# A change to a kernel

A Trainium2 kernel in Tile for eight cores. Each change is traced through the code before it is run; then its result is given, and at the end why.

## The inputs

From the reference program:

~~~python
kernel_name = 'mk_hybrid_d1_jaxref_r8_13b4f2'
~~~

The reference program's inputs, by name, type and shape, before any split over the cores:

~~~text
L0_attn_a_x: bfloat16 [2, 1024, 128]
L0_attn_a_norm_w: bfloat16 [4, 128]
L0_attn_a_W_in: bfloat16 [4, 512, 128]
L0_attn_a_conv_w: bfloat16 [4, 256, 4]
L0_attn_a_conv_b: bfloat16 [4, 256]
L0_attn_a_W_x: bfloat16 [4, 96, 256]
L0_attn_a_W_dt: bfloat16 [4, 256, 64]
L0_attn_a_b_dt: bfloat16 [4, 256]
L0_attn_a_A_log: bfloat16 [4, 256, 16]
L0_attn_a_D: bfloat16 [4, 256]
L0_attn_a_W_out: bfloat16 [4, 128, 256]
L0_attn_b_wq: bfloat16 [128, 128]
L0_attn_b_wk: bfloat16 [128, 128]
L0_attn_b_wv: bfloat16 [128, 128]
L0_attn_b_wo: bfloat16 [128, 128]
L0_attn_b_rf: bfloat16 [32, 8]
L0_ffn_w_router: bfloat16 [128, 8]
L0_ffn_w1: bfloat16 [8, 128, 512]
L0_ffn_b1: bfloat16 [8, 512]
L0_ffn_w2: bfloat16 [8, 512, 128]
L0_ffn_b2: bfloat16 [8, 128]
~~~

## The kernel

This version passes the check below.

~~~python
import math
import numpy as np
import ml_dtypes
import concourse.tile as tile
import concourse.bass as bass
from concourse import mybir
from concourse.libnrt import PhysicalAddress, get_dma_mask_from_physical, logical_to_physical_core_id
F = mybir.dt.float32
FR = mybir.dt.float32r
BF = mybir.dt.bfloat16
A = mybir.ActivationFunctionType
O = mybir.AluOpType
AX = mybir.AxisListType
NL = 4
T = 256
MAN = {mybir.EngineType.DVE, mybir.EngineType.Activation, mybir.EngineType.Pool, mybir.EngineType.PE}
FILL, FILL_H = 2, 5
FILL_A, FILL_B, FILL_C = 6, 3, 10
NE = 4
def input_shard_spec():
    return {"L0_attn_a_x": ("core_a", ("core_b", "hbm"), None)}
def _peer(arm, rank):
    phys = logical_to_physical_core_id(arm.logical - arm.logical % 8 + rank, 0)
    pa = PhysicalAddress.from_phys(phys)
    m = get_dma_mask_from_physical(arm.pa.phys, phys)
    eng = [e for e in range(16) if m >> e & 1]
    return pa.pnc, pa.rid, eng
def kernel(tc, ins, outs):
    nc = tc.nc
    V, G, S, PE = nc.vector, nc.gpsimd, nc.scalar, nc.tensor
    I = {k.replace("L0_", ""): v[tuple(slice(None) for _ in v.shape)] for k, v in ins.items()}
    cst = tc.alloc_tile_pool(name="cst", bufs=1)
    wk = tc.alloc_tile_pool(name="wk", bufs=2)
    st = tc.alloc_tile_pool(name="st", bufs=4)
    ps = tc.alloc_tile_pool(name="ps", bufs=1, space=bass.MemoryType.PSUM)
    def C(shape, dt, name):
        return cst.tile(shape, dt, name=name)
    def W(shape, dt, name, bufs=None, tag=None):
        return wk.tile(shape, dt, name=name, **({"bufs": bufs} if bufs else {}), **({"tag": tag} if tag else {}))
    def bank(dt=F, shape=(128, 512), tag="d", bufs=3):
        return ps.tile(list(shape), dt, name="ps_" + tag, tag=tag, bufs=bufs)
    pf = bank(tag="fill", bufs=1)
    halo = [C([128, 3], F, f"halo{l}") for l in range(NL)]
    hlast = [C([128, 3], F, f"hlast{l}") for l in range(NL)]
    hin = [C([128, 4], F, f"hin{i}") for i in range(NL * 8)]
    hend = [C([128, 4], F, f"hend{i}") for i in range(NL * 8)]
    dsts = halo + hin
    srcs = hlast + hend
    rs = [tc.alloc_semaphore(f"rs{i}") for i in range(len(dsts))]
    ls = [tc.alloc_semaphore(f"ls{i}") for i in range(4)]
    xb = C([128, 2, 128], BF, "xb")
    nc.sync.dma_start(out=xb[:], in_=I["attn_a_x"].rearrange("o (p b) d -> p (o b) d", p=128))
    win = C([128, NL, 4, 128], BF, "win")
    wx = C([96, NL, 256], BF, "wx")
    wdt = C([128, NL, 2, 64], BF, "wdt")
    wout = C([128, NL, 256], BF, "wout")
    cwv = C([128, NL, 2, 4], BF, "cwv")
    vec = C([128, 4, NL, 2], BF, "vec")
    alog = C([128, NL, 2, 16], BF, "alog")
    idb = C([128, 128], BF, "idb")
    idf = C([128, 128], F, "idf")
    eye = nc.inline_tensor(np.eye(128, dtype=np.float32), name="eye128")
    nc.sync.dma_start(out=idf[:], in_=eye[:])
    with nc.allow_non_contiguous_dma(reason="parameter vectors"):
        nc.scalar.dma_start(out=win[:, 0], in_=I["attn_a_W_in"][0].rearrange("(b p) d -> p b d", p=128))
        nc.scalar.dma_start(out=vec[:, 3, :, 0], in_=I["attn_a_norm_w"].rearrange("l p -> p l"))
        nc.scalar.dma_start(out=cwv[:], in_=I["attn_a_conv_w"].rearrange("l (h p) k -> p l h k", p=128))
        for i, k in enumerate(("conv_b", "b_dt", "D")):
            nc.sync.dma_start(out=vec[:, i], in_=I["attn_a_" + k].rearrange("l (h p) -> p l h", p=128))
        nc.sync.dma_start(out=wx[:], in_=I["attn_a_W_x"].rearrange("l r c -> r l c"))
        nc.sync.dma_start(out=wdt[:], in_=I["attn_a_W_dt"].rearrange("l (h p) r -> p l h r", p=128))
        nc.scalar.dma_start(out=alog[:], in_=I["attn_a_A_log"].rearrange("l (h p) n -> p l h n", p=128))
        nc.sync.dma_start(out=wout[:], in_=I["attn_a_W_out"].rearrange("l m c -> m l c"))
        for l in range(1, NL):
            nc.sync.dma_start(out=win[:, l], in_=I["attn_a_W_in"][l].rearrange("(b p) d -> p b d", p=128))
    with tc.tile_critical(done={(rs[i], NE): [dsts[i]] for i in range(len(dsts))}):
        for arm in G.switch_core_id(n=128):
            if arm.logical % 4 == 0:
                for i in range(len(dsts)):
                    G.memset(dsts[i][:], 0.0).then_inc(rs[i], NE)
    def fill(n):
        for _ in range(n):
            PE.matmul(pf[:, 0:256].rearrange("p (a c) -> p a c", a=2), idb[:], idb[:].unsqueeze(1).to_broadcast([128, 2, 128]), start=True, stop=True)
    def send(i):
        sem = ls[i % 4]
        with tc.tile_critical(done={(sem, NE): [srcs[i], dsts[i]]}):
            for arm in G.switch_core_id(n=128):
                r = arm.logical % 8
                if r % 4 < 3:
                    pnc, rid, eng = _peer(arm, r + 1)
                    mask = sum(1 << e for e in eng[(i % 4) * NE : (i % 4) * NE + NE] or eng[:NE])
                    assert bin(mask).count("1") == NE, (arm, eng)
                    G.remote_dma(dsts[i][:], srcs[i][:], rs[i], sem, pnc, rid, mask)
                else:
                    G.sem_inc(sem, NE)
    epsb = C([128, 1], F, "epsb")
    V.memset(epsb[:], 1e-5)
    mhalf = C([128, 2], F, "mhalf")
    V.memset(mhalf[:], -0.5)
    V.tensor_copy(idb[:], idf[:])
    idr = C([128, 128], FR, "idr")
    V.tensor_copy(idr[:], idf[:])
    ones32 = C([128, 128], F, "ones32")
    V.memset(ones32[:], 1.0 / 128)
    onesf = C([128, 128], FR, "onesf")
    V.tensor_copy(onesf[:], ones32[:])
    vecf = C([128, 4, NL, 2], F, "vecf")
    V.memset(vec[:, 3, :, 1], 0.0)
    V.tensor_copy(vecf[:], vec[:])
    cwf = C([128, NL, 2, 4], F, "cwf")
    V.tensor_copy(cwf[:], cwv[:])
    S.preload_act_table_set("natural_log_exp_and_others")
    selc_np = np.zeros((128, 16), np.float32)
    selb_np = np.zeros((128, 2, 16), np.float32)
    m32_np = np.zeros((128, 32), np.float32)
    for n in range(16):
        selc_np[n, n] = 1
        selc_np[64 + n, n] = 1
        selb_np[32 + n, 0, n] = 1
        selb_np[96 + n, 1, n] = 1
    for p in range(128):
        m32_np[p, p % 32] = 1
    selc = C([128, 16, 128], BF, "selc")
    selb = C([128, 2, 16], BF, "selb")
    mfull = C([128, 32, 128], BF, "mfull")
    selc0 = C([128, 16], BF, "selc0")
    m32 = C([128, 32], BF, "m32")
    nc.scalar.dma_start(out=selb[:], in_=nc.inline_tensor(selb_np.astype(ml_dtypes.bfloat16), name="selbc")[:])
    nc.scalar.dma_start(out=m32[:], in_=nc.inline_tensor(m32_np.astype(ml_dtypes.bfloat16), name="m32c")[:])
    nc.scalar.dma_start(out=selc0[:], in_=nc.inline_tensor(selc_np.astype(ml_dtypes.bfloat16), name="selcc")[:])
    wkx, wz, wcb, wxbc, woT, dgD, dgc, pk, pw = {}, {}, {}, {}, {}, {}, {}, {}, {}
    z256 = C([128, 256], F, "z256")
    V.memset(z256[:], 0.0)
    wxbc2 = [C([128, 2, 128], FR, f"wxbc{i}") for i in range(2)]
    for i in range(2):
        V.tensor_copy(wxbc2[i][:].rearrange("p h c -> p (h c)"), z256[:])
    def prep_diag(l, eng):
        dgc[l] = W([128, 2, 4, 128], BF, "dgcw")
        for h in range(2):
            for k in range(4):
                eng.tensor_scalar(dgc[l][:, h, k], idb[:], cwf[:, l, h, k : k + 1], 1.0, O.mult, O.mult)
        dgD[l] = W([128, 2, 128], FR, "dgD")
        for h in range(2):
            G.tensor_scalar(dgD[l][:, h], idb[:], vecf[:, 2, l, h : h + 1], 1.0, O.mult, O.mult)
    def prep_conv(l):
        wkx[l] = W([128, 2, 2, 4, 128], FR, "wkx", bufs=1)
        for h in range(2):
            p = pk[l, h] = bank(tag="bx", bufs=2)
            PE.matmul(p[:], win[:, l, h], dgc[l][:, h].rearrange("p k e -> p (k e)"), start=True, stop=True)
    def prep_conv_hi(l):
        for h in range(2):
            S.copy(wkx[l][:, h, 0].rearrange("p k e -> p (k e)"), pk[l, h][:])
    def prep_lo(l):
        for h in range(2):
            V.tensor_tensor(wkx[l][:, h, 1].rearrange("p k e -> p (k e)"), pk[l, h][:], wkx[l][:, h, 0].rearrange("p k e -> p (k e)"), O.subtract)
    def prep_t(l):
        p = pk[l, 2] = bank(BF, (128, 1024))
        for h in range(2):
            PE.transpose(p[:, h * 128 : h * 128 + 128], win[:, l, 2 + h], idb[:])
            PE.transpose(p[:, 256 + h * 128 : 256 + h * 128 + 96], wx[:, l, h * 128 : h * 128 + 128], idb[0:96, 0:96])
            PE.transpose(p[0:64, 512 + h * 128 : 512 + h * 128 + 128], wdt[:, l, h], idb[:])
            PE.transpose(p[:, 768 + h * 128 : 768 + h * 128 + 128], wout[:, l, h * 128 : h * 128 + 128], idb[:])
    def prep_t_out(l):
        pv = pk[l, 2][:].rearrange("p (w h c) -> p w h c", w=4, h=2)
        pw[l] = W([64, 256], BF, "wdtT")
        S.copy(pw[l][:].rearrange("p (h c) -> p h c", h=2), pv[0:64, 2])
        wz[l] = W([128, 2, 128], FR, "wz")
        S.copy(wz[l][:], pv[:, 0])
        woT[l] = W([128, 2, 128], FR, "woT")
        S.copy(woT[l][:], pv[:, 3])
    def prep_bc(l):
        pv = pk[l, 2][:].rearrange("p (w h c) -> p w h c", w=4, h=2)
        wxbc[l] = wxbc2[l % 2]
        for h in range(2):
            bc = wxbc[l][:, h].rearrange("p (d g n) -> p d g n", d=2, g=2)
            S.copy(bc[:, :, 1, 0:16], pv[:, 1, h, 64:80].unsqueeze(1).to_broadcast([128, 2, 16]))
            S.copy(bc[:, :, 0, 0:16], pv[:, 1, h, 80:96].unsqueeze(1).to_broadcast([128, 2, 16]))
    def prep_dt(l):
        pc = pk[l, 3] = bank()
        for h in range(2):
            PE.matmul(pc[:, h * 256 : h * 256 + 256], wx[0:64, l, h * 128 : h * 128 + 128], pw[l][:], start=True, stop=True)
    def prep_dt_hi(l):
        wcb[l] = W([128, 2, 512], FR, "wcb", bufs=1)
        S.copy(wcb[l][:, 0], pk[l, 3][:])
    def prep_dt_lo(l):
        V.tensor_tensor(wcb[l][:, 1], pk[l, 3][:], wcb[l][:, 0], O.subtract)
    def layernorm(x, out, meanwhile=None):
        mv = W([128, 2, 2], F, "bnmv")
        rstd = W([128, 2], F, "rstd")
        for b in range(2):
            bs = W([128, 6], F, "bnst")
            V.bn_stats(bs[:], x[:, b])
            V.bn_aggr(mv[:, b], bs[:])
            V.tensor_scalar(rstd[:, b : b + 1], mv[:, b, 1:2], 1e-5, None, O.add)
            G.tensor_tensor(rstd[:, b : b + 1], rstd[:, b : b + 1], mhalf[:, 0:1], O.pow)
        if meanwhile:
            meanwhile()
        for b in range(2):
            V.tensor_scalar(out[:, b], x[:, b], mv[:, b, 0:1], rstd[:, b : b + 1], O.subtract, O.mult)
    w1 = C([128, 8, 512], BF, "w1")
    w2 = C([128, 8, 4, 128], BF, "w2")
    b1r = C([32, 128], BF, "b1r")
    b2r = C([8, 128], BF, "b2r")
    b2f = C([8, 128], F, "b2f")
    b1p = C([128, 128], BF, "b1p")
    wvb = C([128, 128], BF, "wvb")
    hpi = C([128, 1], F, "hpi")
    lnm = C([128, 1], F, "lnm")
    wr = C([128, 8], BF, "wr")
    wq4 = C([128, 4, 128], BF, "wq4")
    rft = C([32, 8], BF, "rft")
    def load_expert(e):
        nc.scalar.dma_start(out=w1[:, e], in_=I["ffn_w1"][e])
        nc.scalar.dma_start(out=w2[:, e], in_=I["ffn_w2"][e].rearrange("(b p) d -> p b d", p=128))
    nc.sync.dma_start(out=b1r[:], in_=I["ffn_b1"].rearrange("e (b p) -> (e b) p", p=128))
    nc.sync.dma_start(out=b2r[:], in_=I["ffn_b2"])
    nc.sync.dma_start(out=wr[:], in_=I["ffn_w_router"])
    for i, k in enumerate(("wq", "wk", "wv", "wo")):
        nc.sync.dma_start(out=wq4[:, i], in_=I["attn_b_" + k])
    nc.sync.dma_start(out=rft[:], in_=I["attn_b_rf"])
    hm_np = np.zeros((128, 16), np.float32)
    km_np = np.zeros((128, 4), np.float32)
    for q in range(128):
        hm_np[q, q // 8] = 1
        km_np[q, q // 32] = 1
    hm = C([128, 16], F, "hm")
    km = C([128, 4], F, "km")
    nc.sync.dma_start(out=hm[:], in_=nc.inline_tensor(hm_np, name="hmc")[:])
    nc.sync.dma_start(out=km[:], in_=nc.inline_tensor(km_np, name="kmc")[:])
    wrf = C([128, 8], F, "wrf")
    b1T = C([128, 32], F, "b1T")
    w4T = C([128, 4, 128], F, "w4T")
    rfb = C([128, 16, 32], F, "rfb")
    rfx = C([32, 16, 8], F, "rfx")
    rfTr = C([128, 32], F, "rfTr")
    def late_pool():
        G.tensor_copy(wrf[:], wr[:])
        G.memset(b1p[:], 0.0)
        G.tensor_copy(b1p[0:32], b1r[:])
        G.memset(hpi[:], math.pi / 2)
        G.memset(lnm[:], -0.5 * math.log(32.0))
        G.tensor_copy(b2f[:], b2r[:])
        G.tensor_scalar(rfx[:], rft[:].unsqueeze(1).to_broadcast([32, 16, 8]), 1.0 / (2 * math.pi), 0.0, O.mult, O.add)
    def late_prep():
        p = bank(BF, (128, 1024))
        for i in range(4):
            PE.transpose(p[:, i * 128 : i * 128 + 128], wq4[:, i], idb[:])
        PE.transpose(p[:, 512:544], b1r[:], idb[0:32, 0:32])
        S.copy(w4T[:].rearrange("p a b -> p (a b)"), p[:, 0:512])
        S.copy(wvb[:], p[:, 256:384])
        S.copy(b1T[:], p[:, 512:544])
        p = bank()
        PE.transpose(p[:, 0:32], rfx[:].rearrange("m h d -> m (h d)"), idf[0:32, 0:32])
        S.copy(rfTr[:], p[:, 0:32])
    def late_rfb():
        G.tensor_tensor(rfb[:], hm[:].unsqueeze(2).to_broadcast([128, 16, 32]), rfTr[:].unsqueeze(1).to_broadcast([128, 16, 32]), O.mult)
    def mamba(l, x):
        sq = W([128, T], FR, "sq")
        S.activation(sq[:], x[:], A.Square)
        fill(FILL_B)
        pm = bank()
        PE.matmul(pm[:, 0:T], onesf[:], sq[:], start=True, stop=True)
        r = W([128, T], F, "rms")
        S.activation(r[:], pm[:, 0:T], A.Ln, bias=epsb[:])
        S.activation(r[:], r[:], A.Exp, scale=-0.5)
        S.preload_act_table_set("silu_and_others")
        if l == 0:
            prep_dt(0)
            prep_dt_hi(0)
        fill(FILL_C)
        prep_lo(l)
        if l > 0:
            prep_dt_lo(l)
        hb = W([128, 2, 3 + T], FR, "hb")
        hf = W([128, 3 + T], F, "hf")
        V.scalar_tensor_tensor(hb[:, 0, 3 : 3 + T], x[:], vecf[:, 3, l, 0:1], r[:], O.mult, O.mult)
        V.scalar_tensor_tensor(hf[:, 3 : 3 + T], x[:], vecf[:, 3, l, 0:1], r[:], O.mult, O.mult)
        V.tensor_copy(hb[:, 0, 0:3], halo[l][:])
        G.tensor_copy(hlast[l][:], hf[:, T : T + 3])
        V.tensor_tensor(hb[:, 1, 3 : 3 + T], hf[:, 3 : 3 + T], hb[:, 0, 3 : 3 + T], O.subtract)
        V.tensor_tensor(hb[:, 1, 0:3], halo[l][:], hb[:, 0, 0:3], O.subtract)
        send(l)
        px = [bank(tag="bx", bufs=2) for _ in range(2)]
        pz = bank()
        for h in range(2):
            for k in (3, 2, 1, 0):
                for a in range(2):
                    PE.matmul(px[h][:, 0:T], wkx[l][:, h, a, k], hb[:, 0, k : k + T], start=k == 3 and a == 0, stop=False)
            if h == 0:
                for k in range(2):
                    PE.matmul(pz[:, k * T : k * T + T], wz[l][:, k], hb[:, 0, 3 : 3 + T], start=True, stop=True)
            for k in (3, 2, 1, 0):
                PE.matmul(px[h][:, 0:T], wkx[l][:, h, 0, k], hb[:, 1, k : k + T], start=False, stop=k == 0)
        if l + 1 < NL:
            prep_diag(l + 1, G)
        else:
            late_pool()
        xc = W([128, 2, T], F, "xc")
        xch = W([128, 2, 2, T], FR, "xch", bufs=1)
        sz = W([128, 2, T], F, "sz", bufs=1)
        if l == 0:
            prep_dt_lo(0)
        for h in range(2):
            S.activation(xc[:, h], px[h][:, 0:T], A.Silu, bias=vecf[:, 0, l, h : h + 1])
            V.tensor_copy(xch[:, 0, h], xc[:, h])
            V.tensor_tensor(xch[:, 1, h], xc[:, h], xch[:, 0, h], O.subtract)
            if h == 0:
                S.activation(sz[:].rearrange("p h t -> p (h t)"), pz[:], A.Silu)
        S.preload_act_table_set("softplus")
        pbc = bank()
        pt = [bank(), None]
        def dt_mm(m, h, js=(0, 1, 2)):
            if pt[m] is None:
                pt[m] = bank()
            for j in js:
                a, b = ((0, 0), (1, 0), (0, 1))[j]
                PE.matmul(pt[m][:, 0:T], wcb[l][:, a, h * 256 + m * 128 : h * 256 + m * 128 + 128], xch[:, b, h], start=h == 0 and j == 0, stop=h == 1 and j == 2)
        def bc_mm(h, b):
            PE.matmul(pbc[:, 0:T], wxbc[l][:, h], xch[:, b, h], start=h == 0 and b == 0, stop=h == 1 and b == 1)
        dt_mm(0, 0)
        bc_mm(0, 0)
        bc_mm(0, 1)
        dt_mm(1, 0)
        dt_mm(0, 1, (0, 1))
        bc_mm(1, 0)
        dt_mm(0, 1, (2,))
        bc_mm(1, 1)
        dt_mm(1, 1)
        dl = W([128, 2, T], F, "dl")
        bch = W([128, T], BF, "bch")
        S.activation(dl[:, 0], pt[0][:, 0:T], A.Softplus, bias=vecf[:, 1, l, 0:1])
        V.tensor_copy(bch[:], pbc[:, 0:T])
        S.activation(dl[:, 1], pt[1][:, 0:T], A.Softplus, bias=vecf[:, 1, l, 1:2])
        S.preload_act_table_set("natural_log_exp_and_others")
        u = W([128, 2, T], F, "u", bufs=1)
        uhl = W([128, 2, 8, 2, 32], BF, "uhl", bufs=1)
        u4 = W([128, 2, 8, 128], BF, "u4", bufs=1)
        pu = {}
        def make_u(h):
            (V if h == 0 else G).tensor_tensor(u[:, h], dl[:, h], xc[:, h], O.mult)
        def hi_u(h):
            (V.tensor_copy if h == 0 else S.copy)(uhl[:, h, :, 0], u[:, h].rearrange("p (k t) -> p k t", k=8))
        def finish_u(h):
            uv = u[:, h].rearrange("p (k t) -> p k t", k=8)
            V.tensor_tensor(uhl[:, h, :, 1], uv, uhl[:, h, :, 0], O.subtract)
            pu[h] = bank(BF, (128, 1024))
            for k in range(8):
                for a in range(2):
                    PE.transpose(pu[h][a * 64 : a * 64 + 64, k * 128 : k * 128 + 128], uhl[:, h, k].rearrange("p a t -> p (a t)"), idb[:])
        def copy_u(h):
            for c in range(2):
                (V.tensor_copy if h == 0 and c == 1 else S.copy)(u4[:, h, c * 4 : c * 4 + 4].rearrange("p k d -> p (k d)"), pu[h][:, c * 512 : c * 512 + 512])
        make_u(0)
        V.tensor_tensor(bch[64:128], pbc[64:128, 0:T], bch[64:128], O.subtract)
        pb4 = bank()
        for k in range(8):
            for a in range(4):
                PE.matmul(pb4[a * 32 : a * 32 + 32, k * 16 : k * 16 + 16], bch[:, k * 32 : k * 32 + 32], selb[:, a // 2], start=True, stop=True)
        hi_u(0)
        finish_u(0)
        b4 = W([128, 8, 16], BF, "b4")
        V.tensor_copy(b4[:].rearrange("p k n -> p (k n)"), pb4[:, 0:128])
        bd = W([128, 32, 128], BF, "bd", bufs=1)
        bdk = bd[:].rearrange("p t (k n) -> p t k n", k=8)
        mfk = mfull[:].rearrange("p t (k n) -> p t k n", k=8)
        def make_bd(eng, n0, n1):
            dt = 32 if n1 - n0 == 2 else 16
            for t0 in range(0, 32, dt):
                eng.tensor_tensor(bdk[:, t0 : t0 + dt, :, n0:n1], mfk[:, t0 : t0 + dt, :, n0:n1], b4[:, :, n0:n1].unsqueeze(1).to_broadcast([128, dt, 8, n1 - n0]), O.mult)
        make_bd(V, 0, 2)
        make_bd(G, 10, 16)
        make_u(1)
        bdv = bd[:].rearrange("p t (k n) -> p k n t", k=8)
        crep = W([128, 16, T], F, "crep", bufs=1)
        py = bank(tag="y", bufs=1)
        yz = W([128, 2, T], FR, "yz", bufs=1)
        dAs, hss, hcs = {}, {}, {}
        def crep_g(g):
            pc = bank(tag="cr", bufs=1)
            for j in range(2):
                PE.matmul(pc[:, j * T : j * T + T], selc[:, 2 * g + j], bch[:], start=True, stop=True)
            S.copy(crep[:, 2 * g : 2 * g + 2].rearrange("p n t -> p (n t)"), pc[:])
        def dA_g(h, g, js=(0, 1)):
            if (h, g) not in dAs:
                dAs[h, g] = st.tile([128, 2, T], F, name="dA")
            for j in js:
                n = 2 * g + j
                S.activation(dAs[h, g][:, j], dl[:, h], A.Exp, scale=An[:, l, h, n : n + 1])
        bxs = {}
        def bx_g(h, g):
            pbx = bxs[h, g] = bank(tag="bx", bufs=2)
            pbv = pbx[:].rearrange("p (n k t) -> p k n t", n=2, k=8)
            for k in range(8):
                PE.matmul(pbv[:, k], u4[:, h, k], bdv[:, k, 2 * g : 2 * g + 2], start=True, stop=True)
        def scan_g(h, g):
            pbx = bxs[h, g]
            q = (l * 2 + h) * 4 + g // 2
            if g % 2 == 0:
                hss[h, g // 2] = st.tile([128, 4, T], F, name="hs", bufs=3)
            for j in range(2):
                c = (g % 2) * 2 + j
                V.tensor_tensor_scan(hss[h, g // 2][:, c], dAs[h, g][:, j], pbx[:, j * T : j * T + T], hin[q][:, c : c + 1], O.mult, O.add)
        def hc_g(h, g):
            g4 = g // 2
            q = (l * 2 + h) * 4 + g4
            hs = hss[h, g4]
            if g % 2 == 0:
                hc = hcs[h, g4] = st.tile([128, 4, T], FR, name="hc", bufs=3)
                if h == 1 and g4 == 2:
                    G.tensor_tensor(hc[:, 0:2], hs[:, 0:2], crep[:, 4 * g4 : 4 * g4 + 2], O.mult)
                if h == 1 and g4 == 3:
                    G.tensor_tensor(hc[:, 0], hs[:, 0], crep[:, 4 * g4], O.mult)
                return
            hc = hcs[h, g4]
            (S.copy if h == 1 else G.tensor_copy)(hend[q][:], hs[:, :, T - 1])
            send(NL + q)
            if h == 1 and g4 == 3:
                for j in range(1, 4):
                    V.tensor_tensor(hc[:, j], hs[:, j], crep[:, 4 * g4 + j], O.mult)
            else:
                j = 2 if h == 1 and g4 == 2 else 0
                G.tensor_tensor(hc[:, j:4], hs[:, j:4], crep[:, 4 * g4 + j : 4 * g4 + 4], O.mult)
        def hc_mm(h, g4):
            if g4 == 0:
                PE.matmul(py[:, h * T : h * T + T], dgD[l][:, h], xch[:, 0, h], start=True, stop=False)
            order = (1, 2, 0, 3) if (h == 1 and g4 == 3) else (0, 1, 2, 3)
            for i, j in enumerate(order):
                PE.matmul(py[:, h * T : h * T + T], idr[:], hcs[h, g4][:, j], start=False, stop=g4 == 3 and i == 3)
        def make_yz(h):
            V.tensor_tensor(yz[:, h], py[:, h * T : h * T + T], sz[:, h], O.mult)
        seq = [(h, g) for h in range(2) for g in range(8)]
        fill(4)
        dA_g(0, 0, (0,))
        copy_u(0)
        make_bd(V, 2, 4)
        bx_g(0, 0)
        dA_g(0, 0, (1,))
        crep_g(0)
        dA_g(0, 1)
        crep_g(1)
        bx_g(0, 1)
        for i, (h, g) in enumerate(seq):
            if i + 2 < len(seq):
                h2, g2 = seq[i + 2]
                dA_g(h2, g2)
                if h2 == 0:
                    crep_g(g2)
            scan_g(h, g)
            if i == 0:
                make_bd(V, 4, 10)
            if i + 2 < len(seq):
                bx_g(*seq[i + 2])
            if i >= 5 and i % 2 == 1:
                hc_mm(seq[i - 4][0], seq[i - 4][1] // 2)
            if (h, g) == (0, 1):
                hi_u(1)
            if (h, g) == (0, 2):
                finish_u(1)
            if (h, g) == (0, 4):
                copy_u(1)
            if l + 1 < NL:
                if i == 6:
                    prep_t(l + 1)
                if i == 9:
                    prep_t_out(l + 1)
                if i == 10:
                    prep_dt(l + 1)
                if i == 11:
                    prep_bc(l + 1)
                if i == 12:
                    prep_dt_hi(l + 1)
            elif i == 7:
                late_prep()
            if 1 <= l <= 2 and i % 4 == 1:
                load_expert((l - 1) * 4 + i // 4)
            if (h, g) == (1, 4):
                make_yz(0)
            hc_g(h, g)
            if i < 14:
                fill(FILL if h == 0 else FILL_H)
        hc_mm(1, 2)
        po = bank()
        PE.matmul(po[:, 0:T], woT[l][:, 0], yz[:, 0], start=True, stop=False)
        hc_mm(1, 3)
        if l + 1 < NL:
            prep_conv(l + 1)
            prep_conv_hi(l + 1)
        fill(1)
        make_yz(1)
        PE.matmul(po[:, 0:T], woT[l][:, 1], yz[:, 1], start=False, stop=True)
        fill(FILL_A)
        xo = W([128, T], F, "xT")
        V.tensor_tensor(xo[:], x[:], po[:, 0:T], O.add)
        return xo
    region = tc.manual_schedule(engines=MAN)
    region.__enter__()
    x0 = C([128, 2, 128], F, "x0")
    V.tensor_copy(x0[:], xb[:])
    xn = W([128, 2, 128], F, "xf")
    layernorm(x0, xn, lambda: prep_diag(0, V))
    p = bank()
    for b in range(2):
        PE.transpose(p[:, b * 128 : b * 128 + 128], xn[:, b], idf[:])
    xT = W([128, T], F, "xT")
    V.tensor_copy(xT[:].rearrange("c (p b) -> c b p", b=2), p[:, 0:T].rearrange("c (b p) -> c b p", b=2))
    prep_conv(0)
    prep_conv_hi(0)
    prep_t(0)
    prep_t_out(0)
    prep_bc(0)
    An = C([128, NL, 2, 16], F, "An")
    S.activation(An[:], alog[:], A.Exp)
    G.tensor_scalar(An[:], An[:], -1.0, 0.0, O.mult, O.add)
    G.tensor_copy(selc[:], selc0[:].unsqueeze(2).to_broadcast([128, 16, 128]))
    G.tensor_copy(mfull[:], m32[:].unsqueeze(2).to_broadcast([128, 32, 128]))
    for l in range(NL):
        xT = mamba(l, xT)
    S.preload_act_table_set("gelu_apprx_tanh_and_others")
    x1 = C([128, 2, 128], F, "x1")
    p = bank()
    for b in range(2):
        PE.transpose(p[:, b * 128 : b * 128 + 128], xT[:].rearrange("c (p b) -> c b p", b=2)[:, b], idf[:])
    V.tensor_tensor(x1[:].rearrange("p b d -> p (b d)"), x0[:].rearrange("p b d -> p (b d)"), p[:, 0:256], O.add)
    def norm_T(x):
        xf = W([128, 2, 128], F, "xf")
        layernorm(x, xf)
        fill(16)
        p = bank()
        for b in range(2):
            PE.transpose(p[:, b * 128 : b * 128 + 128], xf[:, b], idf[:])
        xfb = W([128, T], BF, "xfb")
        S.copy(xfb[:], p[:, 0:T])
        xfT = W([128, T], F, "xfT")
        V.tensor_copy(xfT[:], p[:, 0:T])
        return xfT, xfb
    def moe(x, i):
        xfT, xfb = norm_T(x)
        if i == 0:
            late_rfb()
        hbs = {}
        def up(e):
            hbs[e] = W([128, 4, T], BF, "moeh", bufs=3)
            for k in range(2):
                ph = bank()
                for j in range(2):
                    kb = 2 * k + j
                    o = ph[:, j * T : j * T + T]
                    PE.matmul(o, w1[:, e, kb * 128 : kb * 128 + 128], xfb[:], start=True, stop=k == 0)
                    if k == 1:
                        PE.matmul(o, b1p[:], idb[:, e * 4 + kb : e * 4 + kb + 1].to_broadcast([128, T]), start=False, stop=True)
                if k == 0:
                    for j in range(2):
                        S.activation(hbs[e][:, j], ph[:, j * T : j * T + T], A.Gelu_apprx_tanh, bias=b1T[:, e * 4 + j : e * 4 + j + 1])
                else:
                    S.activation(hbs[e][:, 2:4].rearrange("p k t -> p (k t)"), ph[:], A.Gelu_apprx_tanh)
        def down(e, cur, nxt):
            for b in range(2):
                po = bank(tag="y", bufs=1) if (2 * e + b) % 3 == 2 else bank(tag="bx", bufs=2)
                for kb in range(4):
                    PE.matmul(po[:, 0:128], hbs[e][:, kb, b * 128 : b * 128 + 128], w2[:, e, kb], start=kb == 0, stop=kb == 3)
                V.scalar_tensor_tensor(nxt[:, b], po[:, 0:128], wt[:, b, e : e + 1], cur[:, b], O.mult, O.add)
        up(0)
        pl = bank(tag="cr", bufs=1)
        for b in range(2):
            PE.matmul(pl[:, b * 8 : b * 8 + 8], xfT[:, b * 128 : b * 128 + 128], wrf[:], start=True, stop=True)
        lg = W([128, 2, 8], F, "lg")
        V.tensor_copy(lg[:].rearrange("p b e -> p (b e)"), pl[:, 0:16])
        wt = W([128, 2, 8], F, "wt")
        v8 = W([128, 2, 8], F, "v8")
        rep = W([128, 2, 8], F, "rep")
        for b in range(2):
            V.max(v8[:, b], lg[:, b])
        V.tensor_tensor(wt[:], lg[:], v8[:, :, 0:1].to_broadcast([128, 2, 8]), O.subtract)
        th = W([128, 2, 8], F, "th")
        S.activation(th[:], wt[:], A.Tanh, scale=0.5)
        V.memset(v8[:, :, 2:8], 3.0e38)
        for b in range(2):
            V.match_replace(rep[:, b], v8[:, b], lg[:, b], -3.0e38)
        V.tensor_scalar(wt[:], th[:], -1.0, 1.0, O.mult, O.add)
        V.reciprocal(wt[:], wt[:])
        V.scalar_tensor_tensor(wt[:], th[:], 1.0, wt[:], O.add, O.mult)
        sm = W([128, 2], F, "sm")
        V.tensor_reduce(sm[:], wt[:], AX.X, O.add)
        V.reciprocal(sm[:], sm[:])
        for b in range(2):
            V.tensor_scalar(rep[:, b], rep[:, b], -3.0e38, sm[:, b : b + 1], O.is_equal, O.mult)
        V.tensor_tensor(wt[:], wt[:], rep[:], O.mult)
        up(1)
        xo = C([128, 2, 128], F, f"xmoe{i}")
        cur = x
        for e in range(8):
            if e + 2 < 8:
                up(e + 2)
            nxt = xo if e == 7 else W([128, 2, 128], F, "moeacc", bufs=3)
            down(e, cur, nxt)
            cur = nxt
            if e == 2:
                pw8 = bank(tag="cr", bufs=1)
                for b in range(2):
                    PE.transpose(pw8[0:8, b * 128 : b * 128 + 128], wt[:, b], idf[:])
                w8 = W([8, 256], F, "w8")
                V.tensor_copy(w8[:], pw8[0:8, 0:256])
            if e == 4:
                pb = bank(tag="cr", bufs=1)
                for b in range(2):
                    PE.matmul(pb[:, b * 128 : b * 128 + 128], w8[:, b * 128 : b * 128 + 128], b2f[:], start=True, stop=True)
                nxt = W([128, 2, 128], F, "moeacc", bufs=3)
                V.tensor_tensor(nxt[:].rearrange("p b d -> p (b d)"), cur[:].rearrange("p b d -> p (b d)"), pb[:, 0:256], O.add)
                cur = nxt
        return xo
    x2 = moe(x1, 0)
    S.preload_act_table_set("natural_log_exp_and_others")
    MAG = 12582912.0
    TP = -6.2831850
    xfT, xfb = norm_T(x2)
    pq = bank()
    PE.matmul(pq[:, T : 2 * T], w4T[:, 1], xfT[:], start=True, stop=True)
    pq2 = bank()
    PE.matmul(pq2[:, 0:T], w4T[:, 0], xfT[:], start=True, stop=True)
    qkT = W([128, 2, T], F, "qkT", bufs=1, tag="u")
    V.tensor_copy(qkT[:, 1], pq[:, T : 2 * T])
    S.copy(qkT[:, 0], pq2[:, 0:T])
    q2 = W([128, 2, T], F, "q2", bufs=1, tag="yz")
    S.activation(q2[:].rearrange("p a t -> p (a t)"), qkT[:].rearrange("p a t -> p (a t)"), A.Square)
    def project_k(b):
        pp = bank(tag="bx", bufs=2)
        PE.matmul(pp[:], qkT[:, 1, b * 128 : b * 128 + 128], rfb[:].rearrange("p h m -> p (h m)"), start=True, stop=True)
        return pp
    def project_q(k):
        pp = bank(tag="bx", bufs=2)
        PE.matmul(pp[:, 0:T], rfb[:, 4 * k : 4 * k + 4].rearrange("p h m -> p (h m)"), qkT[:, 0], start=True, stop=True)
        return pp
    def trig(items, n):
        ys = []
        for pp, out_c, out_s in items:
            y = W([128, 512], F, "tgy", bufs=2, tag="xc")
            ys.append(y)
            V.tensor_scalar(y[:, 0:n], pp, MAG, None, O.add)
            V.scalar_tensor_tensor(y[:, 0:n], y[:, 0:n], MAG, pp, O.subtract, O.subtract)
            S.activation(out_s, y[:, 0:n], A.Sin, scale=TP)
        for y, (pp, out_c, out_s) in zip(ys, items):
            y2 = W([128, 512], F, "tgy2", bufs=2, tag="dl")
            V.scalar_tensor_tensor(y2[:, 0:n], y[:, 0:n], -1.0, y[:, 0:n], O.mult, O.max)
            S.activation(out_c, y2[:, 0:n], A.Sin, scale=TP, bias=hpi[:])
    fill(3)
    pk0 = project_k(0)
    pn2 = bank(tag="cr", bufs=1)
    for a in (1, 0):
        for b in range(2):
            PE.matmul(pn2[:, (a * 2 + b) * 16 : (a * 2 + b) * 16 + 16], q2[:, a, b * 128 : b * 128 + 128], hm[:], start=True, stop=True)
    pk1 = project_k(1)
    pv = bank()
    for b in range(2):
        PE.matmul(pv[:, b * 128 : b * 128 + 128], xfb[:, b * 128 : b * 128 + 128], wvb[:], start=True, stop=True)
    scl = W([128, 2, 2, 16], F, "scl", bufs=1)
    sclf = scl[:].rearrange("p a b h -> p (a b h)")
    S.activation(sclf, pn2[:, 0:64], A.Exp, scale=-0.5, bias=lnm[:])
    S.preload_act_table_set("trig_and_small")
    kcs = W([128, 2, 2, 512], BF, "kcs", bufs=1, tag="crep")
    trig([(pk0[:], kcs[:, 0, 0], kcs[:, 0, 1]), (pk1[:], kcs[:, 1, 0], kcs[:, 1, 1])], 512)
    vp = W([128, 2, 16, 9], BF, "vp", bufs=1)
    for b in range(2):
        V.tensor_tensor(vp[:, b, :, 0:8], pv[:, b * 128 : b * 128 + 128].rearrange("p (h d) -> p h d", d=8), scl[:, 1, b].unsqueeze(2).to_broadcast([128, 16, 8]), O.mult)
        V.tensor_copy(vp[:, b, :, 8:9], scl[:, 1, b].unsqueeze(2))
    pkv = bank(tag="cr", bufs=1)
    for c in (1, 0):
        for k in range(4):
            o = pkv[:, (c * 4 + k) * 36 : (c * 4 + k) * 36 + 36]
            for b in range(2):
                PE.matmul(o, kcs[:, b, c, k * 128 : k * 128 + 128], vp[:, b, 4 * k : 4 * k + 4].rearrange("p h v -> p (h v)"), start=b == 0, stop=b == 1)
    kvm = W([128, 8, 4, 9], F, "kvm", bufs=1)
    V.tensor_tensor(kvm[:], pkv[:, 0:288].rearrange("p (a h v) -> p a h v", a=8, h=4), km[:].unsqueeze(1).unsqueeze(3).to_broadcast([128, 8, 4, 9]), O.mult)
    kv = W([128, 8, 9], F, "kv")
    V.tensor_reduce(kv[:], kvm[:].rearrange("p a h v -> p a v h"), AX.X, O.add)
    kvall = C([128, 8, 72], F, "kvall")
    with tc.collective(replica_groups=[list(range(8))], shared_outs=[kvall[:]], sems=1) as cc:
        (recv,) = cc.sems
        inc = cc.remote_dma_broadcast_einops(kvall[:], kv[:].rearrange("p a v -> p (a v)"), remote_sem=recv, repeat="R p f -> S p R f")
        cc.wait_inc(recv, inc, acquire=[kvall[:]])
    qcs = W([128, 2, 4, T], BF, "qcs", bufs=1, tag="bd")
    for k in (0, 2):
        trig([(project_q(j)[:, 0:T], qcs[:, 0, j], qcs[:, 1, j]) for j in (k, k + 1)], T)
    fill(20)
    S.preload_act_table_set("gelu_apprx_tanh_and_others")
    pid = V.partition_id()
    grp = V.snap((pid // 4) * 4)
    kvs = W([128, 72], F, "kvs")
    V.tensor_reduce(kvs[:], kvall[:, bass.ds(grp, 4), :].rearrange("p r f -> p f r"), AX.X, O.add)
    kvd = W([128, 8, 4, 9], BF, "kvd", bufs=1)
    V.tensor_tensor(kvd[:], kvs[:].rearrange("p (a v) -> p a v", a=8).unsqueeze(2).to_broadcast([128, 8, 4, 9]), km[:].unsqueeze(1).unsqueeze(3).to_broadcast([128, 8, 4, 9]), O.mult)
    x3 = C([128, 2, 128], F, "x3")
    pn = bank()
    for b in range(2):
        for k in range(4):
            for c in range(2):
                PE.matmul(pn[:, b * 144 + k * 36 : b * 144 + k * 36 + 36], qcs[:, c, k, b * 128 : b * 128 + 128], kvd[:, c * 4 + k].rearrange("p h v -> p (h v)"), start=c == 0, stop=c == 1)
    fill(10)
    nd = W([128, 2, 16, 9], F, "nd", bufs=1)
    V.tensor_tensor(nd[:].rearrange("p b h v -> p (b h) v"), pn[:, 0:288].rearrange("p (a v) -> p a v", v=9), scl[:, 0].rearrange("p b h -> p (b h)").unsqueeze(2).to_broadcast([128, 32, 9]), O.mult)
    den = W([128, 32], F, "den")
    ndv = nd[:].rearrange("p b h v -> p (b h) v")
    V.tensor_scalar(den[:], ndv[:, :, 8], 1e-6, None, O.max)
    V.reciprocal(den[:], den[:])
    ao = W([128, 32, 8], F, "ao", bufs=1)
    V.tensor_tensor(ao[:], ndv[:, :, 0:8], den[:].unsqueeze(2).to_broadcast([128, 32, 8]), O.mult)
    pt = bank()
    for b in range(2):
        PE.transpose(pt[:, b * 128 : b * 128 + 128], ao[:, b * 16 : b * 16 + 16].rearrange("p h d -> p (h d)"), idf[:])
    fill(4)
    aoT = W([128, 256], F, "aoT")
    V.tensor_copy(aoT[:], pt[:, 0:256])
    po = bank()
    for b in range(2):
        PE.matmul(po[:, b * 128 : b * 128 + 128], aoT[:, b * 128 : b * 128 + 128], w4T[:, 3], start=True, stop=True)
    V.tensor_tensor(x3[:].rearrange("p b d -> p (b d)"), x2[:].rearrange("p b d -> p (b d)"), po[:, 0:256], O.add)
    x4 = moe(x3, 1)
    yo = C([128, 256], BF, "yo")
    V.tensor_copy(yo[:], x4[:].rearrange("p b d -> p (b d)"))
    yall = W([128, 8, 256], BF, "yall", bufs=1, tag="u4")
    with tc.collective(replica_groups=[list(range(8))], shared_outs=[yall[:]], sems=1) as cc:
        (recv,) = cc.sems
        inc = cc.remote_dma_broadcast_einops(yall[:], yo[:], remote_sem=recv, repeat="R p f -> S p R f")
        cc.wait_inc(recv, inc, acquire=[yall[:]])
    ov = outs[0].rearrange("a (r p b) d -> p a r (b d)", r=4, p=128)
    yv = yall[:].rearrange("p (a r) f -> p a r f", a=2)
    for a in range(2):
        for r in range(0, 4, 2):
            (nc.sync if r else nc.scalar).dma_start(out=ov[:, a, r : r + 2], in_=yv[:, a, r : r + 2])
    region.__exit__(None, None, None)
    for pl in (ps, st, wk, cst):
        pl.release()
~~~

## The check

Each version is built for the chip and then run in the instruction-level simulator with its race detector on. The run must end, and the outputs must be finite and agree with the reference within bounds. A version can fail by a data race, a semaphore race, a deadlock, NaN or inf, wrong values, a read of memory that it has not written, or a refusal by the build. The simulator fills memory that was never written with NaN and refuses most reads of bytes that still belong to an earlier tile. Tile gives a tile its slot at its first write; tiles of one tag take their slots in the order in which the code first writes them, while other ready work may be reordered; a deadlock over slots is found when the kernel is built.

## Change 1, to the kernel above

~~~diff
--- before.py
+++ after.py
@@ -345,8 +345,7 @@
             V.tensor_tensor(uhl[:, h, :, 1], uv, uhl[:, h, :, 0], O.subtract)
             pu[h] = bank(BF, (128, 1024))
             for k in range(8):
-                for a in range(2):
-                    PE.transpose(pu[h][a * 64 : a * 64 + 64, k * 128 : k * 128 + 128], uhl[:, h, k].rearrange("p a t -> p (a t)"), idb[:])
+                PE.transpose(pu[h][:, k * 128 : k * 128 + 128], uhl[:, h, k].rearrange("p a t -> p (a t)").unsqueeze(1).to_broadcast([128, 2, 64]), idb[:])
         def copy_u(h):
             for c in range(2):
                 (V.tensor_copy if h == 0 and c == 1 else S.copy)(u4[:, h, c * 4 : c * 4 + 4].rearrange("p k d -> p (k d)"), pu[h][:, c * 512 : c * 512 + 512])
~~~

### Trace

1. The diff has one hunk, in `finish_u(h)`. Per `k`, two transposes of a `[128, 64]` slice of `uhl`, into partitions 0-63 and 64-127 of `pu[h]`, become one transpose. Its `in_` is `[128, 2, 64]` with a repeat step of 0, and its output is `pu[h][:, k*128 : k*128+128]`. Buffers touched are `uhl` (read), `idb` (read) and `pu[h]`, tag "d". No semaphore, tag, bufs count or tile shape changes.

2. Source bytes. `uhl` is `[128, 2, 8, 2, 32]` BF. `uhl[:, h, k]` is `[128, 2, 32]`, merged to `[128, 64]` with step 1: columns 0-31 hold the high part, 32-63 the low part. For h=0, `hi_u(0)` writes index 0 by `V.tensor_copy` and the `O.subtract` in `finish_u` writes index 1, both before the transposes. For h=1, `hi_u(1)` runs at (0,1) through `S.copy`, and `finish_u(1)` at (0,2). Every byte read has a writer earlier in the code, under the same tile, so Tile has a dependency to wait on.

3. Index check at k=0. Formerly output row a*64+j, column d, took `uhl[d, h, 0]` flat element j, for a=0 and a=1. In the new form flat column c of `[2, 64]` maps to a=c//64, j=c%64. Row 0 is j=0, row 63 is j=63, row 64 is j=0 again and row 127 is j=63. At k=3 the columns are 384:512, and at k=7 they are 896:1024, the last of 1024. Every row and column matches the old result.

4. Does the output remain one legal PSUM target? `pu[h]` is BF `(128, 1024)`, 2048 bytes per partition, one 2 KiB bank. Each output is 128 columns of 2 bytes, 256 bytes, starting at a multiple of 256. The Trainium skill's PSUM page says a 2-byte transpose writes pairs into an aligned 4-byte word and places them correctly for unit step, even runs and 4-byte starts. Run length 128 and step 1 meet that, so no neighbour is zeroed.

5. Does clearing of written bits hurt another group? The same page says such a transpose clears the bank's bits and overwrites. The eight transposes accumulate nothing, and two live tiles never share a bank. Clearing all four quadrants instead of two therefore loses no partial sum.

6. Operand sizes. The contraction runs over 128 partitions of `uhl` against `idb[:]`, `[128, 128]`. Taking `out = in.T @ identity`, `in` supplies 2*64 = 128 stationary columns, which fills the array and yields 128 output partitions; `idb` streams 128 columns. Dtypes are BF in, BF identity, BF out, as for a transpose that writes its input dtype uncast. The output start partition is 0, so the column tile is 0.

7. Is a zero-step outer dim legal in the data operand? The SBUF page gives an operand as one start address and up to four step/count pairs, with partitions from dim 0 alone. The pattern here is row step x 128, 0 x 2, 1 x 64; dim 0 still steps one row, and the later steps stay inside the row. Reads may repeat addresses, and nothing writes through this pattern.

8. Does the fast weight load alter this? The TensorE page describes four chunks of 32 columns and a column-step limit. Chunk boundaries at 32, 64 and 96 line up with the half boundaries of 64: chunk 2 would have to restart at element 0. The Trainium skill does not say how a two-dimensional column pattern is chunked. The printed code nowhere else gives a stationary operand with two free dims, while `fill` gives a moving operand one and reshapes its output to match. Whether the builder compares `in_`'s second dim, 2, with the output's 128 partitions is not shown. This remains open, as a possible refusal only.

9. Readers. `copy_u(h)` reads `pu[h][:, c*512 : c*512+512]` over 128 partitions: four transposes each, all written. The removed inner loop carried no wait. The dependency from the last transpose to the copy comes from the tile access. TensorE instruction order stays k=0 to 7, and fewer instructions do not reorder first writes of tag "d": `pu[0]` still follows `pb4`.

10. Weighing. Values, coverage, bank use and ordering agree with the old form. The riskiest new access is the zero-step `[128, 2, 64]` operand, closed for addressing by the step/count form and the 128-column total. A builder shape check is the only remaining doubt, and no printed line shows one that bites. The forecast is a pass.

Verdict before the run: it passes the check (chance of passing: 66 in 100).

### Result

The version was refused by the build.

~~~text
AssertionError: matmul: the stationary operand (lhsT) lowers to [[1024, 128], [0, 2], [1, 64]], which must be a [K, M] pattern with exactly one free dimension (got 3 dims including the partition dim); slice or rearrange lhsT so its free dims merge (the compiler back end: "RHS AP can only have one free dimension")
~~~

## Trying a fix

The message says that a stationary operand may have one free dimension, and lists the one it got as [[1024, 128], [0, 2], [1, 64]]. The 1024 is the partition step of `uhl`, 2*8*2*32 elements; [0, 2] is the repeat and [1, 64] the run. Change 1 adds `.unsqueeze(1).to_broadcast([128, 2, 64])` in `finish_u`, and steps 0 and 1 cannot merge. Step 8 left the two free dimensions open. A repair that keeps one transpose per `k` for all 128 rows of `pu[h]` has to supply 128 real columns in one free dimension, so both copies must be stored. Doubling `uhl` would cost 2048 bytes more per partition. Its two halves h are used one after the other, so one 2048-byte tile per h with `bufs=1` holds the copies in the old space. The broadcast in `fill` is a moving operand and stands.

~~~diff
--- before.py
+++ after.py
@@ -334,5 +334,5 @@
         S.preload_act_table_set("natural_log_exp_and_others")
         u = W([128, 2, T], F, "u", bufs=1)
-        uhl = W([128, 2, 8, 2, 32], BF, "uhl", bufs=1)
+        uhl = {}
         u4 = W([128, 2, 8, 128], BF, "u4", bufs=1)
         pu = {}
@@ -340,11 +340,12 @@
             (V if h == 0 else G).tensor_tensor(u[:, h], dl[:, h], xc[:, h], O.mult)
         def hi_u(h):
-            (V.tensor_copy if h == 0 else S.copy)(uhl[:, h, :, 0], u[:, h].rearrange("p (k t) -> p k t", k=8))
+            uhl[h] = W([128, 8, 2, 2, 32], BF, "uhl", bufs=1)
+            (V.tensor_copy if h == 0 else S.copy)(uhl[h][:, :, :, 0], u[:, h].rearrange("p (k t) -> p k t", k=8).unsqueeze(2).to_broadcast([128, 8, 2, 32]))
         def finish_u(h):
-            uv = u[:, h].rearrange("p (k t) -> p k t", k=8)
-            V.tensor_tensor(uhl[:, h, :, 1], uv, uhl[:, h, :, 0], O.subtract)
+            uv = u[:, h].rearrange("p (k t) -> p k t", k=8).unsqueeze(2).to_broadcast([128, 8, 2, 32])
+            V.tensor_tensor(uhl[h][:, :, :, 1], uv, uhl[h][:, :, :, 0], O.subtract)
             pu[h] = bank(BF, (128, 1024))
             for k in range(8):
-                PE.transpose(pu[h][:, k * 128 : k * 128 + 128], uhl[:, h, k].rearrange("p a t -> p (a t)").unsqueeze(1).to_broadcast([128, 2, 64]), idb[:])
+                PE.transpose(pu[h][:, k * 128 : k * 128 + 128], uhl[h][:, k].rearrange("p r a t -> p (r a t)"), idb[:])
         def copy_u(h):
             for c in range(2):
~~~

Each transpose now reads 128 stored columns at step 1, in the order copy, part, time, which gives the old rows. The tile for h=1 waits on the transposes of h=0, all issued earlier, so the single slot closes no cycle, and the space total stays. New risks are the three free dimensions in `S.copy` and `V.tensor_copy`, and that wait in the scalar queue. The printed `make_bd` already uses three on another instruction. A pass is likely. Chance of passing: 90 in 100.

The patched version passed the check.

The run confirms that the stored copies satisfy the build and give outputs that agree with the reference within the check's bounds; the patched version was not run on a chip. The patch cures the fault and keeps one transpose per `k`. `hi_u(1)` in `S.copy` now has a slot dependency on the h=0 transposes, where it formerly wrote its own half of `uhl`. In the code's order this gives up no overlap: the `S.copy` of `crep_g(0)` stands earlier in the scalar queue and reads matmuls issued after those transposes. Both fills of `uhl` write each value twice. No other printed stationary operand needs mending.

## Why change 1 failed

The deciding rule comes from the message: a stationary operand is a `[K, M]` pattern with exactly one free dimension. At inner step 1, two free dims merge only if the outer step equals the inner extent, so the repeat is refused whatever values it would give. Before the change, two transposes each took the merged `[128, 64]` slice, and the duplicate rows came from writing `pu[h]` at partitions 0 and 64 separately.

On a chip. The build refuses this version, so no program exists and nothing reaches a chip.

The trace in hindsight. Step 8 reached the place and named a build refusal, but left it open and leaned on fast weight load and on a comparison of 2 with 128 partitions. Neither is the rule that bit. Step 7 closed too early: "one start address and up to four step/count pairs" is the general operand form, and it does not show that the weight load accepts every such form. Step 6 had already spoken of "stationary columns", so the question of its free dims belonged there.

The evidence was printed. `fill` puts its zero-step `to_broadcast([128, 2, 128])` on the moving side and passes plain `idb[:]` as stationary. The multi-dim weights `dgD[l][:, h]` and `selc[:, 2 * g + j]` are sliced to one free dim, and the stationary operands from `uhl`, `rfx`, `ao` and, in `project_q`, `rfb` are merged by `rearrange`. Step 8 noticed that no stationary operand has two free dims, yet step 10 gave it no weight. Steps 3 and 5, on values and written bits, hold; the patched version relies on both.

To carry over. When a change puts a broadcast or reshaped view into a transpose's data or a matmul's `lhsT`, write out its step/count pairs and check that the free dims merge into one; a zero-step repeat over a longer run does not.
